# A change to a kernel

A Trainium2 kernel in raw Bass. Each change is traced through the code before it is run; then its result is given, and at the end why.

## The inputs

From the reference program:

~~~python
kernel_name = 'mk_cond_seq_d1_seqx_r4_7ba63e'
_drawn_inputs = setup_inputs
def setup_inputs(seed: int=0):
    np.random.seed(seed)
    _w = jnp.asarray
    def _rec_inputs():
        import jax
        import jax.numpy as jnp
        _rk = jax.random.key(seed)
        x = -0.0003482 + 1 * jax.random.normal(jax.random.fold_in(_rk, 1), (32, 256, 288), jnp.float32)
        _lenS = 256 - jax.random.randint(jax.random.fold_in(_rk, 7), (32,), 0, max(1, 256 // 4) + 1, jnp.int32)
        _lenS2 = 256 - jax.random.randint(jax.random.fold_in(_rk, 8), (32,), 0, max(1, 256 // 4) + 1, jnp.int32)
        cond_1152 = 0.00257642 + 1.0011 * jax.random.normal(jax.random.fold_in(_rk, 11), (32, 288), jnp.float32)
        return (x, cond_1152)
    x, cond_1152 = _rec_inputs()
    def _L0_cond_setup():
        import jax, jax.numpy as jnp
        import numpy as np
        from jax.scipy.linalg import expm
        N, D, COND_DIM = (288, 64, 288)
        B, T = (16, 256)
        def _rotation(cond, W, b):
            v = jax.nn.silu(cond) @ W.T + b
            iu, ju = jnp.triu_indices(D, k=1)
            A = jnp.zeros((cond.shape[0], D, D), dtype=v.dtype)
            A = A.at[:, iu, ju].set(v).at[:, ju, iu].set(-v)
            return expm(A)
        key = jax.random.key(seed)
        k1, k2, k3, k4, k5 = jax.random.split(key, 5)
        x = jax.random.normal(k1, (B, T, N), dtype=jnp.float32)
        cond = jax.random.normal(k2, (B, COND_DIM), dtype=jnp.float32)
        P = jax.random.normal(k3, (N, D), dtype=jnp.float32)
        n_skew = D * (D - 1) // 2
        bound = 1.0 / np.sqrt(COND_DIM)
        W = jax.random.uniform(k4, (n_skew, COND_DIM), minval=-bound, maxval=bound, dtype=jnp.float32)
        b = jax.random.uniform(k5, (n_skew,), minval=-bound, maxval=bound, dtype=jnp.float32)
        return {'x': x, 'cond': cond, 'P': P, 'W': W, 'b': b}
    _L0_cond_all = _L0_cond_setup()
    _L0_cond_in = {k: v for k, v in _L0_cond_all.items() if k in ('P', 'W', 'b')}
    del _L0_cond_all
    return {'x': x, 'cond_1152': cond_1152, 'L0_cond_P': _L0_cond_in['P'], 'L0_cond_W': _L0_cond_in['W'], 'L0_cond_b': _L0_cond_in['b']}
def setup_inputs(seed=0):
    import zlib
    import numpy as np
    out = dict(_drawn_inputs(seed))
    spreads = {}
    factors = {}
    for name, (base, spread) in spreads.items():
        noise = np.random.default_rng([zlib.crc32(name.encode()), seed]).standard_normal(out[name].shape)
        drawn = base * np.exp(spread * noise) if base else spread * noise
        out[name] = jnp.asarray(drawn.astype(out[name].dtype))
    for name, factor in factors.items():
        out[name] = (out[name] * factor).astype(out[name].dtype)
    return out
~~~

## The kernel

This version passes the check below. Parts that the changes do not touch are left out, as marked.

~~~python
from contextlib import ExitStack
import concourse.bass as bass
from concourse import mybir
F32 = mybir.dt.float32
F32R = mybir.dt.float32r
BF16 = mybir.dt.bfloat16
I32 = mybir.dt.int32
ALU = mybir.AluOpType
ACT = mybir.ActivationFunctionType
AX = mybir.AxisListType
NB = 32
T = 256
N = 288
D = 64
NC = 3
KC = N // NC
GB = 2
NG = NB // GB
BT = GB * T
NQ = NB // 2
PG = 4
NPG = NQ // PG
Q = 32
JH = Q // 2
IDLE_START, IDLE_G, IDLE_N0, IDLE_N, IDLE_S, IDLE_F = 20, 4, 3, 1, 1, 6
LEVELS = 3
EXTRA = 10
NORM_LIMIT = 21.0
NEWTON = 6
SWEEPS = 12
GENERAL_NEWTON = 24
NEWTON_TOL = 1e-4
SIGN_MARGIN = 256.0
C2, C3, C4, C5, C6 = 0.0416666571657677, 0.00138887393400706, 2.479333172713527e-05, 2.734932968796656e-07, 1.8413557053625046e-09
S1, S2, S3, S4, S5 = 0.166666591359001, 0.008333188068671657, 0.00019832099913381806, 2.7302947877662567e-06, 2.1809401449776777e-08
def rotation_kernel(nc, xb, cond, pc, pt, wd, bd, out):
    with ExitStack() as ctx:
        def sb(name, shape, dt=F32):
            return ctx.enter_context(nc.sbuf_tensor(name, shape, dt))
        def sem(name):
            return ctx.enter_context(nc.semaphore(name))
        x = sb("x", [KC, NG, NC, BT])
        def at_room(*tensors):
            with ExitStack() as room:
                return [room.enter_context(nc.sbuf_tensor(name, shape, dt)) for name, shape, dt in tensors]
        wq, xs = at_room(("wq", [KC + 1, NC, JH, 4 * Q], F32), ("xs", [KC, 2, NC, 2, BT], F32R))
        pair = [128, NQ, 2, D]
        bdz, bdz2, zz, r1, sc, zb = at_room(
            ("bdz", [128, NQ, 128], F32), ("bdz2", [128, NQ, 128], F32),
            ("zz", pair, F32), ("r1", pair, F32), ("sc", pair, F32), ("zb", pair, F32))
        zz_flat, r1_flat = (t[:, :, :, :].rearrange("p q k d -> p (q k d)") for t in (zz, r1))
        v1, v2, tri1, tri2 = (zz_flat[:, k:k + 512].rearrange("p (q j) -> p q j", q=NQ) for k in range(0, 2048, 512))
        tri3, tri4 = (r1_flat[:, k:k + 512].rearrange("p (q j) -> p q j", q=NQ) for k in range(0, 1024, 512))
        fh, em, tmp, fl, ys = at_room(
            ("fh", [128, NB, 2, D], F32R), ("em", [128, NQ, D], F32), ("tmp", [KC, 2, BT], F32),
            ("fl", [128, NB, 2, D], F32R), ("ys", [128, 2, 2, BT], F32R))
# ... lines 57 to 71 left out
        onesm = sb("onesm", [128, 128])
        upm = sb("upm", [128, Q])
        lom = sb("lom", [128, Q])
        ups = sb("ups", [128, Q])
        los = sb("los", [128, Q])
# ... lines 77 to 87 left out
        ul = sb("ul", [D, 2 * D])
# ... lines 89 to 102 left out
        vsq = sb("vsq", [128, JH, NB])
        vss = sb("vss", [128, NB])
        cnt = sb("cnt", [128, 1])
        nfac = sb("nfac", [128, 1])
        fac = sb("fac", [128, 1])
        more = sb("more", [1, 1], I32)
        bdb = sb("bdb", [128, NQ, 128])
        wst = sb("wst", [128, 2, BT], F32R)
        ps = [ctx.enter_context(nc.psum_tensor(f"ps{i}", [128, 512], F32)) for i in range(8)]
        pq = ps[0:2]
        py = ps[2:4]
        pe_ = ps[4:8]
        out_banks = (pe_[0], pe_[1], pq[0]), (pq[1], pe_[2], pe_[3])
        p_in, pt_in, c_in = sem("p_in"), sem("pt_in"), sem("c_in")
        w_in = [sem(f"w_in{i}") for i in range(4)]
        b_in = sem("b_in")
        x_in = [sem("x_in0"), sem("x_in1")]
# ... lines 120 to 124 left out
        dv = sem("dv")
        g_ps, gdiag, groot = sem("g_ps"), sem("gdiag"), sem("groot")
        qr_mm, qr_sb = sem("qr_mm"), sem("qr_sb")
        y_mm, y_sb = sem("y_mm"), sem("y_sb")
        v_mm, b_sb = sem("v_mm"), sem("b_sb")
        vsq_done, vss_sb, vss_mm, v1_sb, v2_sb = sem("vsq_done"), sem("vss_sb"), sem("vss_mm"), sem("v1_sb"), sem("v2_sb")
        fac_sb = sem("fac_sb")
        p_hi, p_lo, x_hi, x_lo_pool, x_lo_dve = sem("p_hi"), sem("p_lo"), sem("x_hi"), sem("x_lo_pool"), sem("x_lo_dve")
        bd0, bdz_clear = sem("bd0"), sem("bdz_clear")
        flags = sem("flags")
        st_mm, st_sb = sem("st_mm"), sem("st_sb")
        ex_mm = sem("ex_mm")
        ex_act, ex_dve, ex_pool = sem("ex_act"), sem("ex_dve"), sem("ex_pool")
# ... lines 138 to 142 left out
        y_hi, y_lo_dve, y_lo_pool = sem("y_hi"), sem("y_lo_dve"), sem("y_lo_pool")
        w_mm, w_hi, w_lo = sem("w_mm"), sem("w_hi"), sem("w_lo")
        o_mm, o_dve, o_act, o_pool = sem("o_mm"), sem("o_dve"), sem("o_act"), sem("o_pool")
# ... lines 146 to 148 left out
        def _(sp):
            sp.dma_start(pcs[:, :, :], pc).then_inc(p_in, 16)
            sp.dma_start(pts[:, :], pt).then_inc(pt_in, 16)
            sp.dma_start(cnd[:, :, :], cond).then_inc(c_in, 16)
            sp.dma_start(x[:, 0, :, :], xb[0, :, :, :]).then_inc(x_in[0], 16)
            sp.dma_start(x[:, 1, :, :], xb[1, :, :, :]).then_inc(x_in[1], 16)
            sp.dma_start(wq[KC:KC + 1, 0, :, :], bd).then_inc(b_in, 16)
            WQ = JH // 4
            for k in range(4):
                for r in range(2):
                    g = 2 + 2 * k + r
                    sp.wait_ge(x_in[r], 16 * (k + 1))
                    sp.dma_start(x[:, g, :, :], xb[g, :, :, :]).then_inc(x_in[r], 16)
                sp.dma_start(wq[0:KC, :, k * WQ:(k + 1) * WQ, :], wd[:, :, k * WQ:(k + 1) * WQ, :]).then_inc(w_in[k], 16)
            for k in range(4, NG // 2 - 1):
                for r in range(2):
                    g = 2 + 2 * k + r
                    sp.wait_ge(x_in[r], 16 * (k + 1))
                    sp.dma_start(x[:, g, :, :], xb[g, :, :, :]).then_inc(x_in[r], 16)
            for g in range(NG):
                sp.wait_ge(o_dve, 2 * g + 2)
                sp.wait_ge(o_pool, g + 1)
                sp.dma_start(out[g, :, :, :], x[:, g, :, :]).then_inc(stored, 16)
            sp.wait_ge(stored, 16 * NG)
        @block.gpsimd
        def _(pool):
            n = [0]
            def link(ins):
                n[0] += 1
                ins.then_inc(pool_chain, 1)
                pool.wait_ge(pool_chain, n[0])
# ... lines 180 to 203 left out
            link(nc.gpsimd.memset(colm[:, 0:D], 1.0))
            link(nc.gpsimd.memset(colm[:, D:2 * D], 0.0))
            link(nc.gpsimd.memset(onesm[:, :], 1.0))
            nc.gpsimd.memset(silu[KC:KC + 1, :, :], 1.0).then_inc(masks, 1)
            with pool.Fori(0, NG // 2) as h:
                for r in range(2):
                    pool.wait_ge(x_hi, h * 2 + (r + 1))
                    nc.gpsimd.tensor_tensor(xs[:, r, 0:2, 1, :], x[:, bass.ds(h * 2 + r, 1), 0:2, :].rearrange("p a c t -> p (a c) t"),
                                            xs[:, r, 0:2, 0, :].bitcast(F32), ALU.subtract).then_inc(x_lo_pool, 1)
            nc.gpsimd.memset(bdb[:, :, :], 0.0).then_inc(bdz_clear, 1)
            pool.wait_ge(v_mm, 1)
            nc.gpsimd.memset(bdz[:, :, :], 0.0)
            nc.gpsimd.memset(bdz2[:, :, :], 0.0).then_inc(bdz_clear, 1)
            with pool.Fori(0, LEVELS + 1) as lv:
                for g in range(NPG):
                    qs = slice(g * PG, (g + 1) * PG)
                    pool.wait_ge(ex_dve, lv * NPG + (3 * NPG + g + 1))
                    nc.gpsimd.tensor_tensor(bdb[0:D, qs, 0:D], sc[0:D, qs, 1, :],
                                            onesm[0:D, 0:D].rearrange("p (a d) -> p a d", a=1).to_broadcast([D, PG, D]),
                                            ALU.mult).then_inc(ex_pool, 1)
            for g in range(-1, NG):
                if g % 2 == 0 and g + 1 < NG:
                    pool.wait_ge(y_hi, g + 2)
                    nc.gpsimd.tensor_tensor(ys[:, 1, 1, :], y[:, g + 1, :], ys[:, 1, 0, :].bitcast(F32),
                                            ALU.subtract).then_inc(y_lo_pool, 1)
                if g >= 1:
                    k = g - 1
                    pool.wait_ge(o_act, k + 1)
                    nc.gpsimd.tensor_tensor(x[:, k, 2, :], x[:, k, 2, :], tmp[:, k % 2, :], ALU.add).then_inc(o_pool, 1)
            pool.wait_ge(o_act, NG)
            nc.gpsimd.tensor_tensor(x[:, NG - 1, 2, :], x[:, NG - 1, 2, :], tmp[:, (NG - 1) % 2, :], ALU.add).then_inc(o_pool, 1)
        def f_twice(k):
            return pe_[k][:, :].rearrange("p (b a d) -> p b a d", b=8, a=1).to_broadcast([128, 8, 2, D])
        @block.scalar
        def _(act):
            act.wait_ge(c_in, 16)
            nc.scalar.activation(cexp[:, :, :], cnd[:, :, :], ACT.Exp, scale=-1.0).then_inc(exp_done, 1)
            act.wait_ge(gdiag, 1)
            nc.scalar.activation(small[:, 1:2], small[:, 0:1], ACT.Sqrt).then_inc(groot, 1)
            act.wait_ge(p_in, 16)
            nc.scalar.activation(phl[:, :, 0, :], pcs[:, :, :], ACT.Copy).then_inc(p_hi, 1)
            for r in range(2):
                act.wait_ge(x_in[r], 16)
                nc.scalar.activation(xs[:, r, :, 0, :], x[:, r, :, :], ACT.Copy).then_inc(x_hi, 1)
            with act.Fori(0, NG // 2 - 1) as h:
                for r in range(2):
                    act.wait_ge(y_mm, h * 2 + (r + 1))
                    nc.scalar.activation(y[:, bass.ds(h * 2 + r, 1), :].rearrange("p a t -> p (a t)"),
                                         py[r][:, :], ACT.Copy).then_inc(y_sb, 1)
                    act.wait_ge(x_in[r], h * 16 + 32)
                    nc.scalar.activation(xs[:, r, :, 0, :], x[:, bass.ds(h * 2 + (2 + r), 1), :, :].rearrange("p a c t -> p (a c) t"),
                                         ACT.Copy).then_inc(x_hi, 1)
            for g in (NG - 2, NG - 1):
                act.wait_ge(y_mm, g + 1)
                nc.scalar.activation(y[:, g, :], py[g % 2][:, :], ACT.Copy).then_inc(y_sb, 1)
            act.wait_ge(v_mm, 1)
            nc.scalar.activation(vsq[:, :, :].rearrange("p j b -> p (j b)"), pe_[0][:, :], ACT.Square).then_inc(vsq_done, 1)
            act.wait_ge(fac_sb, 1)
            act.wait_ge(v1_sb, 4)
            for h in range(2):
                nc.scalar.activation(zb[h * D:h * D + Q, :, 1, Q:D], v1[h * D + Q:(h + 1) * D, :, :], ACT.Copy,
                                     scale=fac[h * D + Q:(h + 1) * D, 0:1]).then_inc(b_sb, 1)
            act.wait_ge(v2_sb, 1)
            for h in range(2):
                nc.scalar.activation(zb[h * D + Q:(h + 1) * D, :, 1, 0:Q], v2[h * D + Q:(h + 1) * D, :, :], ACT.Copy,
# ... lines 269 to 289 left out
            def y_high(g):
                if g >= 2:
                    act.wait_ge(w_mm, g - 1)
                nc.scalar.activation(ys[:, g % 2, 0, :], y[:, g, :], ACT.Copy).then_inc(y_hi, 1)
            act.wait_ge(em_sb, 1)
            y_high(0)
            def f_high(k):
                act.wait_ge(f_mm, k + 1)
                nc.scalar.activation(fh[:, k * 8:(k + 1) * 8, :, :], f_twice(k), ACT.Copy).then_inc(f_hi, 1)
            f_high(0)
            f_high(1)
            for g in range(NG + 1):
                if g + 1 < NG:
                    y_high(g + 1)
                if g < NG:
                    act.wait_ge(w_mm, g + 1)
                    if g >= 2:
                        act.wait_ge(o_mm, 3 * (g - 1))
                    nc.scalar.activation(wst[:, g % 2, :], py[g % 2][:, :], ACT.Copy).then_inc(w_hi, 1)
                if g in (1, 2):
                    f_high(g + 1)
                if g >= 1:
                    k = g - 1
                    act.wait_ge(o_mm, 3 * k + 3)
                    if k >= 2:
                        act.wait_ge(o_pool, k - 1)
# ... lines 316 to 344 left out
        def q1_pe(mmsem):
            nc.tensor.matmul(pq[1][0:D, 0:D], pts[:, 0:D], xx[:, 0:D], start=True, stop=True)
            nc.tensor.matmul(pq[1][0:D, D:2 * D], xx[:, 0:D], pts[:, 0:D], start=True, stop=True).then_inc(mmsem, 1)
        def q1_dve(v, mmsem, k, sbsem, dvsem, base):
            v.wait_ge(mmsem, k)
            nc.vector.tensor_copy(qq[:, :], pq[1][0:D, 0:2 * D]).then_inc(dvsem, 1)
            v.wait_ge(dvsem, base + 1)
            nc.vector.tensor_tensor_reduce(out=junk[:, 0:D], in0=qq[:, 0:D], in1=ident[0:D, 0:D], scale=0.5, scalar=-0.5,
                                           op0=ALU.mult, op1=ALU.add, accum_out=qh[:, 0:1]).then_inc(dvsem, 1)
            v.wait_ge(dvsem, base + 2)
            nc.vector.memset(ul[:, :], 0.0).then_inc(sbsem, 1)
        def sweep_pe(pe, mmsem, sbsem, k):
            pe.wait_ge(sbsem, k)
            nc.tensor.matmul(pq[0][:, D:2 * D], ul[:, :], ul[:, D:2 * D], start=True, stop=True)
            nc.tensor.matmul(pq[0][0:D, 0:D], ul[:, D:2 * D], ul[:, 0:D], start=True, stop=True).then_inc(mmsem, 1)
        def x_low(v, g, r):
            v.wait_ge(x_hi, g + 1)
            src = x[:, g, 2, :] if isinstance(g, int) else x[:, bass.ds(g, 1), 2, :].rearrange("p a t -> p (a t)")
            nc.vector.tensor_tensor(xs[:, r, 2, 1, :], src, xs[:, r, 2, 0, :].bitcast(F32), ALU.subtract).then_inc(x_lo_dve, 1)
        SWEEP_DV = 5
        def sweep_dve(v, mmsem, k, sbsem, dvsem, base, dst):
            v.wait_ge(mmsem, k)
            nc.vector.tensor_tensor_reduce(out=junk[:, 0:D], in0=pq[0][0:D, 0:D], in1=ident[0:D, 0:D],
                                           scale=-0.5, scalar=qh[:, 0:1], op0=ALU.mult, op1=ALU.add,
                                           accum_out=hp[:, 0:1]).then_inc(dvsem, 1)
            nc.vector.tensor_tensor(cc[:, :], qq[:, :], pq[0][0:D, 0:2 * D], ALU.subtract).then_inc(dvsem, 1)
            v.wait_ge(dvsem, base + 1)
            nc.vector.scalar_tensor_tensor(out=uh[:, :], in0=hp[:, :], scalar=-0.5, in1=hp[:, :],
                                           op0=ALU.is_ge, op1=ALU.add).then_inc(dvsem, 1)
            v.wait_ge(dvsem, base + 2)
            nc.vector.tensor_scalar(cl[:, :], cc[:, :], 4.0, -4.0, ALU.min, ALU.max).then_inc(dvsem, 1)
            v.wait_ge(dvsem, base + 3)
            nc.vector.reciprocal(ur[:, :], uh[:, :]).then_inc(dvsem, 1)
            v.wait_ge(dvsem, base + 4)
            nc.vector.tensor_tensor(dst[:, 0:D], cl[:, 0:D], su[:, :], ALU.mult)
            v.wait_ge(dvsem, base + 5)
            nc.vector.scalar_tensor_tensor(out=dst[:, D:2 * D], in0=cl[:, D:2 * D], scalar=ur[:, 0:1],
                                           in1=suh[:, :], op0=ALU.mult, op1=ALU.mult).then_inc(sbsem, 1)
        GEN_STEPS = D * GENERAL_NEWTON
        GEN_X = 3 * GEN_STEPS + 1
# ... lines 385 to 409 left out
        def _(v):
            count = [0]
            def out_(ins):
                ins.then_inc(dv, 1)
                count[0] += 1
                return count[0]
            def start_x():
                for h in range(2):
                    last = nc.vector.tensor_scalar(xx[:, h * D:(h + 1) * D], ident[0:D, 0:D], small[:, 2:3], None, ALU.mult)
                return last
# ... lines 420 to 446 left out
            k = 3 * NEWTON + 1
            q1_dve(v, qr_mm, k, qr_sb, dv, count[0])
            count[0] += 2
            base = count[0]
            with_x = (NG - NEWTON) // 2
            with v.Fori(0, with_x) as i:
                for r in range(2):
                    sweep_dve(v, qr_mm, i * 2 + (k + 1 + r), qr_sb, dv, i * (2 * SWEEP_DV) + (base + r * SWEEP_DV), ul)
                    x_low(v, i * 2 + (NEWTON + r), r)
            with v.Fori(2 * with_x, SWEEPS) as i:
                sweep_dve(v, qr_mm, i + (k + 1), qr_sb, dv, i * SWEEP_DV + base, ul)
            count[0] += SWEEPS * SWEEP_DV
            k += SWEEPS + 1
            sweep_dve(v, qr_mm, k, qr_sb, dv, count[0], ul2)
            count[0] += SWEEP_DV
            v.wait_ge(qr_sb, k + 1)
            v.wait_ge(dv, out_(nc.vector.tensor_tensor(junk[:, :], ul[:, :], ul2[:, :], ALU.subtract)))
            v.wait_ge(dv, out_(nc.vector.tensor_scalar(small[:, 4:5], hp[:, :], 2.0, 1.0, ALU.mult, ALU.add)))
            v.wait_ge(dv, out_(nc.vector.tensor_reduce(small[:, 5:6], junk[:, :], AX.X, ALU.max, apply_absolute_value=True)))
            v.wait_ge(dv, out_(nc.vector.tensor_scalar(stats[:, 1:2], small[:, 5:6], SIGN_MARGIN, None, ALU.mult)))
            nc.vector.tensor_reduce(stats[:, 2:3], small[:, 4:5], AX.X, ALU.max, apply_absolute_value=True, negate=True).then_inc(st_sb, 1)
            v.wait_ge(st_mm, 1)
# ... lines 469 to 490 left out
            v.wait_ge(uu_mm, 1)
            nc.vector.tensor_scalar(uuh[:, :], pq[1][:, 0:N], sg[:, 0:1], None, ALU.mult).then_inc(uu_sb, 1)
            v.wait_ge(uu_sb, 1)
            nc.vector.scalar_tensor_tensor(out=uul[:, :], in0=pq[1][:, 0:N], scalar=sg[:, 0:1], in1=uuh[:, :].bitcast(F32),
                                           op0=ALU.mult, op1=ALU.subtract).then_inc(uu_sb, 1)
            v.wait_ge(vsq_done, 1)
            nc.vector.tensor_reduce(vss[:, :], vsq[:, :, :].rearrange("p j b -> p b j"), AX.X, ALU.add).then_inc(vss_sb, 1)
            for jh in range(2):
                for h in range(2):
                    src = pe_[0][jh * D:(jh + 1) * D, :].rearrange("p (j b) -> p b j", j=JH)
                    nc.vector.tensor_copy(v1[h * D:(h + 1) * D, :, jh * JH:(jh + 1) * JH],
                                          src[:, h * NQ:(h + 1) * NQ, :]).then_inc(v1_sb, 1)
            v.wait_ge(v1_sb, 4)
            nc.vector.transpose(v2[:, :, :].rearrange("p q j -> p (q j)"), v1[:, :, :].rearrange("p q j -> p (q j)")).then_inc(v2_sb, 1)
            v.wait_ge(vss_mm, 1)
            v.wait_ge(dv, out_(nc.vector.tensor_reduce(cnt[:, :], pe_[1][:, 0:NB], AX.X, ALU.max)))
            nc.vector.tensor_scalar(more[0:1, 0:1], cnt[0:1, :], NORM_LIMIT ** 2, None, ALU.is_gt).then_inc(flags, 1)
            v.wait_ge(dv, out_(nc.vector.tensor_scalar(fac[:, :], cnt[:, :], NORM_LIMIT ** 2, (2.0 ** -EXTRA - 1.0) * 2.0 ** -LEVELS,
                                                       ALU.is_gt, ALU.mult)))
            v.wait_ge(dv, out_(nc.vector.tensor_scalar(fac[:, :], fac[:, :], 2.0 ** -LEVELS, None, ALU.add)))
            nc.vector.tensor_scalar(nfac[:, :], fac[:, :], -1.0, None, ALU.mult).then_inc(fac_sb, 1)
            nc.vector.tensor_scalar(ups[:, :], upm[:, :], fac[:, 0:1], None, ALU.mult)
            v.wait_ge(dv, out_(nc.vector.tensor_scalar(los[:, :], lom[:, :], fac[:, 0:1], None, ALU.mult)))
            v.wait_ge(v2_sb, 1)
            v.wait_ge(y_mm, NG)
            for dst, src, mask in ((tri1, v1, ups), (tri2, v2, los), (tri3, v2, ups), (tri4, v1, los)):
                last = out_(nc.vector.tensor_tensor(dst[:, :, :], src[:, :, :],
                                                    mask[:, :].rearrange("p (a j) -> p a j", a=1).to_broadcast([128, NQ, Q]), ALU.mult))
            v.wait_ge(dv, last)
            for h in range(2):
                rows, other = slice(h * D, h * D + Q), slice(h * D + Q, (h + 1) * D)
                nc.vector.tensor_tensor(zb[rows, :, 1, 0:Q], tri1[rows, :, :], tri2[rows, :, :], ALU.subtract).then_inc(b_sb, 1)
                nc.vector.tensor_tensor(zb[other, :, 1, Q:D], tri3[rows, :, :], tri4[rows, :, :], ALU.subtract).then_inc(b_sb, 1)
            v.wait_ge(b_sb, 8)
            v.wait_ge(bdz_clear, 1)
            for h in range(2):
                last = nc.vector.tensor_copy(bdb[h * D:(h + 1) * D, :, h * D:(h + 1) * D], zb[h * D:(h + 1) * D, :, 1, :])
            last.then_inc(bd0, 1)
            def diag_from_psum(dst, g, scale):
                qs = slice(g * PG, (g + 1) * PG)
                for h in range(2):
                    last = nc.vector.tensor_scalar(
                        dst[h * D:(h + 1) * D, qs, h * D:(h + 1) * D],
                        pe_[g][h * D:(h + 1) * D, 0:PG * D].rearrange("p (q d) -> p q d", q=PG), scale, None, ALU.mult)
                return last
# ... lines 536 to 573 left out
            with v.Fori(0, LEVELS) as lv:
                for g in range(NPG):
# ... lines 576 to 578 left out
                    nc.vector.scalar_tensor_tensor(out=sc[:, qs, 1, :], in0=sc[:, qs, 1, :], scalar=2.0, in1=pg[:, :, 0, :],
                                                   op0=ALU.mult, op1=ALU.add).then_inc(ex_dve, 1)
            v.wait_ge(ex_act, (3 + LEVELS) * NPG)
            v.wait_ge(ex_pool, (1 + LEVELS) * NPG)
            v.wait_ge(ex_dve, (4 + LEVELS) * NPG)
            deeper = v.value_load(more[0:1, 0:1], min_val=0, max_val=1)
            with v.If(deeper):
                with v.Fori(0, EXTRA) as lv:
                    for g in range(NPG):
# ... lines 588 to 599 left out
            nc.vector.scalar_tensor_tensor(out=em[:, :, :], in0=sc[:, :, 0, :], scalar=-0.5, in1=sc[:, :, 1, :],
                                           op0=ALU.mult, op1=ALU.add).then_inc(em_sb, 1)
            def f_low(k):
                v.wait_ge(f_hi, k + 1)
                nc.vector.tensor_tensor(fl[:, k * 8:(k + 1) * 8, :, :], f_twice(k), fh[:, k * 8:(k + 1) * 8, :, :].bitcast(F32),
                                        ALU.subtract).then_inc(f_lo, 1)
            for g in range(NG + 1):
                if g < NG and g % 2 == 0:
                    v.wait_ge(y_hi, g + 1)
                    nc.vector.tensor_tensor(ys[:, 0, 1, :], y[:, g, :], ys[:, 0, 0, :].bitcast(F32), ALU.subtract).then_inc(y_lo_dve, 1)
                if g == 0:
                    f_low(0)
                    f_low(1)
                if g < NG:
                    v.wait_ge(w_hi, g + 1)
                    nc.vector.tensor_tensor(wst[D:128, g % 2, :], py[g % 2][D:128, :], wst[D:128, g % 2, :].bitcast(F32),
                                            ALU.subtract).then_inc(w_lo, 1)
                if g in (1, 2):
                    f_low(g + 1)
                if g >= 1:
                    for c in range(2):
                        v.wait_ge(o_mm, 3 * (g - 1) + c + 1)
                        nc.vector.tensor_tensor(x[:, g - 1, c, :], out_banks[(g - 1) % 2][c][0:KC, :], x[:, g - 1, c, :], ALU.add).then_inc(o_dve, 1)
        @block.tensor
        def _(pe):
            def keep_clock(n, bank=pe_[3]):
                for _ in range(n):
                    nc.tensor.matmul(bank[:, :], idle[:, 0:128], idle[:, :], start=True, stop=True)
# ... lines 628 to 631 left out
                last = nc.tensor.matmul(pq[0][0:D, 0:D], pcs[:, c, :], pcs[:, c, :], start=(c == 0), stop=(c == NC - 1))
            last.then_inc(g_ps, 1)
            def y_part(g, r, c, k):
                if k == 0 and c == 0:
                    pe.wait_ge(x_lo_pool, g + 1)
                    if not isinstance(g, int) or g >= 2:
                        pe.wait_ge(y_sb, g - 1)
                if k == 0 and c == 2:
                    pe.wait_ge(x_lo_dve, g + 1)
                ins = nc.tensor.matmul(py[r][:, :], phl[:, c, :, :].rearrange("p k d -> p (k d)"), xs[:, r, c, k, :],
                                       start=(c == 0 and k == 0), stop=(c == NC - 1 and k == 1))
                if c == NC - 1 and k == 1:
                    ins.then_inc(y_mm, 1)
            def y_chunk(g, r, c):
                for k in range(2):
                    y_part(g, r, c, k)
            def block_fill(g, r):
                it = iter(range(NC))
                def fill():
                    y_chunk(g, r, next(it))
                    keep_clock(IDLE_N)
                return fill
            def v_column(j):
                if j % (JH // 4) == 0:
                    pe.wait_ge(w_in[j // (JH // 4)], 16)
                for c in range(NC):
                    kc = KC + 1 if c == 0 else KC
                    last = nc.tensor.matmul(pe_[0][:, j * NB:(j + 1) * NB], wq[0:kc, c, j, :],
                                            silu[0:kc, c, :], start=(c == 0), stop=(c == NC - 1))
                if j == JH - 1:
                    last.then_inc(v_mm, 1)
# ... lines 663 to 678 left out
            for j in range(SWEEPS):
                sweep_pe(pe, qr_mm, qr_sb, k + 1 + j)
                if j + NEWTON - 1 < NG:
                    for c in range(NC):
                        y_chunk(j + NEWTON - 1, (j + NEWTON - 1) % 2, c)
                for _ in range(JH * (j + 1) // SWEEPS - JH * j // SWEEPS):
                    v_column(next(columns))
                keep_clock(IDLE_S)
            k += SWEEPS + 1
            sweep_pe(pe, qr_mm, qr_sb, k)
            pe.wait_ge(st_sb, 1)
# ... lines 690 to 696 left out
            pe.wait_ge(final, 1)
            nc.tensor.matmul(pq[1][:, 0:N], xd[:, :, :].rearrange("p k d -> p (k d)"), pts[:, :],
                             start=True, stop=True).then_inc(uu_mm, 1)
            pe.wait_ge(vss_sb, 1)
            nc.tensor.matmul(pe_[1][:, 0:NB], onesm[:, :], vss[:, :], start=True, stop=True).then_inc(vss_mm, 1)
            def products(g, left, right, done, idle_after=0):
                if idle_after:
                    keep_clock(idle_after)
                for q in range(PG):
                    p = g * PG + q
                    last = nc.tensor.matmul(pe_[g][:, q * 2 * D:(q + 1) * 2 * D], left[:, p, :],
                                            right[:, p, :, :].rearrange("p k d -> p (k d)"), start=True, stop=True)
                last.then_inc(done, 1)
# ... lines 710 to 722 left out
            with pe.Fori(0, LEVELS) as lv:
                for g in range(NPG):
                    pe.wait_ge(ex_act, lv * NPG + (2 * NPG + g + 1))
                    pe.wait_ge(ex_pool, lv * NPG + (g + 1))
                    products(g, bdb, sc, ex_mm)
            pe.wait_ge(ex_pool, NPG * (1 + LEVELS))
            pe.wait_ge(ex_act, (3 + LEVELS) * NPG)
            pe.wait_ge(flags, 2)
            deeper = pe.value_load(more[0:1, 0:1], min_val=0, max_val=1)
            with pe.If(deeper):
                for g in range(NPG):
# ... lines 734 to 781 left out
def kernel(x, cond_1152, L0_cond_P, L0_cond_W, L0_cond_b):
# ... lines 783 to 787 left out
    P = np.asarray(L0_cond_P)
# ... lines 789 to 796 left out
    W = np.asarray(L0_cond_W)
# ... lines 798 to 801 left out
    args = [nc.dram_tensor(k, a.shape, mybir.dt.from_np(a.dtype), kind="ExternalInput").ap() for k, a in arrays.items()]
    out = nc.dram_tensor("out", xb.shape, F32, kind="ExternalOutput").ap()
# ... lines 804 to 808 left out
~~~

## The check

Each version is built for the chip and then run in the instruction-level simulator with its race detector on. The run must end, and the outputs must be finite and agree with the reference within bounds. A version can fail by a data race, a semaphore race, a deadlock, NaN or inf, wrong values, a read of memory that it has not written, or a refusal by the build. The simulator fills memory that was never written with NaN and refuses most reads of bytes that still belong to an earlier tile.

## Change 1, to the kernel above

~~~diff
--- before.py
+++ after.py
@@ -22,11 +22,12 @@
 NPG = NQ // PG
 Q = 32
 JH = Q // 2
-IDLE_START, IDLE_G, IDLE_N0, IDLE_N, IDLE_S, IDLE_F = 20, 4, 3, 1, 1, 6
+IDLE_START, IDLE_G, IDLE_N0, IDLE_N, IDLE_S, IDLE_S2, IDLE_F = 6, 4, 3, 1, 0, 2, 3
 LEVELS = 3
 EXTRA = 10
 NORM_LIMIT = 21.0
 NEWTON = 6
+V_SWEEPS = 8
 SWEEPS = 12
 GENERAL_NEWTON = 24
 NEWTON_TOL = 1e-4
@@ -45,12 +46,11 @@
                 return [room.enter_context(nc.sbuf_tensor(name, shape, dt)) for name, shape, dt in tensors]
         wq, xs = at_room(("wq", [KC + 1, NC, JH, 4 * Q], F32), ("xs", [KC, 2, NC, 2, BT], F32R))
         pair = [128, NQ, 2, D]
-        bdz, bdz2, zz, r1, sc, zb = at_room(
-            ("bdz", [128, NQ, 128], F32), ("bdz2", [128, NQ, 128], F32),
-            ("zz", pair, F32), ("r1", pair, F32), ("sc", pair, F32), ("zb", pair, F32))
-        zz_flat, r1_flat = (t[:, :, :, :].rearrange("p q k d -> p (q k d)") for t in (zz, r1))
-        v1, v2, tri1, tri2 = (zz_flat[:, k:k + 512].rearrange("p (q j) -> p q j", q=NQ) for k in range(0, 2048, 512))
-        tri3, tri4 = (r1_flat[:, k:k + 512].rearrange("p (q j) -> p q j", q=NQ) for k in range(0, 1024, 512))
+        bdz, zb, zz, r1, sc, bdz2 = at_room(
+            ("bdz", [128, NQ, 128], F32), ("zb", pair, F32), ("zz", pair, F32),
+            ("r1", pair, F32), ("sc", pair, F32), ("bdz2", [128, NQ, 128], F32))
+        flat = zz[:, :, :, :].rearrange("p q k d -> p (q k d)")
+        v1, v2, tri1, tri2 = (flat[:, k:k + 512].rearrange("p (q j) -> p q j", q=NQ) for k in range(0, 2048, 512))
         fh, em, tmp, fl, ys = at_room(
             ("fh", [128, NB, 2, D], F32R), ("em", [128, NQ, D], F32), ("tmp", [KC, 2, BT], F32),
             ("fl", [128, NB, 2, D], F32R), ("ys", [128, 2, 2, BT], F32R))
@@ -107,12 +107,14 @@
         fac = sb("fac", [128, 1])
         more = sb("more", [1, 1], I32)
         bdb = sb("bdb", [128, NQ, 128])
+        (vtri,) = at_room(("vtri", [128, 1024], F32))
+        tri3, tri4 = (vtri[:, k * 512:(k + 1) * 512].rearrange("p (q j) -> p q j", q=NQ) for k in range(2))
         wst = sb("wst", [128, 2, BT], F32R)
         ps = [ctx.enter_context(nc.psum_tensor(f"ps{i}", [128, 512], F32)) for i in range(8)]
         pq = ps[0:2]
         py = ps[2:4]
         pe_ = ps[4:8]
-        out_banks = (pe_[0], pe_[1], pq[0]), (pq[1], pe_[2], pe_[3])
+        out_banks = (pe_[0], pq[0], pq[1]), (pe_[1], pe_[2], pe_[3])
         p_in, pt_in, c_in = sem("p_in"), sem("pt_in"), sem("c_in")
         w_in = [sem(f"w_in{i}") for i in range(4)]
         b_in = sem("b_in")
@@ -125,13 +127,13 @@
         dv = sem("dv")
         g_ps, gdiag, groot = sem("g_ps"), sem("gdiag"), sem("groot")
         qr_mm, qr_sb = sem("qr_mm"), sem("qr_sb")
-        y_mm, y_sb = sem("y_mm"), sem("y_sb")
+        xs_used, y_sb = sem("xs_used"), sem("y_sb")
         v_mm, b_sb = sem("v_mm"), sem("b_sb")
         vsq_done, vss_sb, vss_mm, v1_sb, v2_sb = sem("vsq_done"), sem("vss_sb"), sem("vss_mm"), sem("v1_sb"), sem("v2_sb")
         fac_sb = sem("fac_sb")
         p_hi, p_lo, x_hi, x_lo_pool, x_lo_dve = sem("p_hi"), sem("p_lo"), sem("x_hi"), sem("x_lo_pool"), sem("x_lo_dve")
         bd0, bdz_clear = sem("bd0"), sem("bdz_clear")
-        flags = sem("flags")
+        flags, more_sb = sem("flags"), sem("more_sb")
         st_mm, st_sb = sem("st_mm"), sem("st_sb")
         ex_mm = sem("ex_mm")
         ex_act, ex_dve, ex_pool = sem("ex_act"), sem("ex_dve"), sem("ex_pool")
@@ -204,15 +206,17 @@
             link(nc.gpsimd.memset(colm[:, 0:D], 1.0))
             link(nc.gpsimd.memset(colm[:, D:2 * D], 0.0))
             link(nc.gpsimd.memset(onesm[:, :], 1.0))
+            link(nc.gpsimd.memset(bdb[:, :, :], 0.0))
             nc.gpsimd.memset(silu[KC:KC + 1, :, :], 1.0).then_inc(masks, 1)
             with pool.Fori(0, NG // 2) as h:
                 for r in range(2):
-                    pool.wait_ge(x_hi, h * 2 + (r + 1))
-                    nc.gpsimd.tensor_tensor(xs[:, r, 0:2, 1, :], x[:, bass.ds(h * 2 + r, 1), 0:2, :].rearrange("p a c t -> p (a c) t"),
-                                            xs[:, r, 0:2, 0, :].bitcast(F32), ALU.subtract).then_inc(x_lo_pool, 1)
-            nc.gpsimd.memset(bdb[:, :, :], 0.0).then_inc(bdz_clear, 1)
+                    for c in range(2):
+                        pool.wait_ge(x_hi, h * 6 + (3 * r + c + 1))
+                        nc.gpsimd.tensor_tensor(xs[:, r, c, 1, :], x[:, bass.ds(h * 2 + r, 1), c, :].rearrange("p a t -> p (a t)"),
+                                                xs[:, r, c, 0, :].bitcast(F32), ALU.subtract).then_inc(x_lo_pool, 1)
             pool.wait_ge(v_mm, 1)
-            nc.gpsimd.memset(bdz[:, :, :], 0.0)
+            nc.gpsimd.memset(bdz[:, :, :], 0.0).then_inc(bdz_clear, 1)
+            pool.wait_ge(xs_used, 3 * NG)
             nc.gpsimd.memset(bdz2[:, :, :], 0.0).then_inc(bdz_clear, 1)
             with pool.Fori(0, LEVELS + 1) as lv:
                 for g in range(NPG):
@@ -221,17 +225,15 @@
                     nc.gpsimd.tensor_tensor(bdb[0:D, qs, 0:D], sc[0:D, qs, 1, :],
                                             onesm[0:D, 0:D].rearrange("p (a d) -> p a d", a=1).to_broadcast([D, PG, D]),
                                             ALU.mult).then_inc(ex_pool, 1)
-            for g in range(-1, NG):
-                if g % 2 == 0 and g + 1 < NG:
-                    pool.wait_ge(y_hi, g + 2)
-                    nc.gpsimd.tensor_tensor(ys[:, 1, 1, :], y[:, g + 1, :], ys[:, 1, 0, :].bitcast(F32),
-                                            ALU.subtract).then_inc(y_lo_pool, 1)
-                if g >= 1:
-                    k = g - 1
-                    pool.wait_ge(o_act, k + 1)
-                    nc.gpsimd.tensor_tensor(x[:, k, 2, :], x[:, k, 2, :], tmp[:, k % 2, :], ALU.add).then_inc(o_pool, 1)
-            pool.wait_ge(o_act, NG)
-            nc.gpsimd.tensor_tensor(x[:, NG - 1, 2, :], x[:, NG - 1, 2, :], tmp[:, (NG - 1) % 2, :], ALU.add).then_inc(o_pool, 1)
+            def y_low_odd(g):
+                pool.wait_ge(y_hi, g + 1)
+                nc.gpsimd.tensor_tensor(ys[:, 1, 1, :], y[:, g, :], ys[:, 1, 0, :].bitcast(F32), ALU.subtract).then_inc(y_lo_pool, 1)
+            y_low_odd(1)
+            for k in range(NG):
+                if k % 2 == 0 and k + 3 < NG:
+                    y_low_odd(k + 3)
+                pool.wait_ge(o_act, k + 1)
+                nc.gpsimd.tensor_tensor(x[:, k, 2, :], x[:, k, 2, :], tmp[:, k % 2, :], ALU.add).then_inc(o_pool, 1)
         def f_twice(k):
             return pe_[k][:, :].rearrange("p (b a d) -> p b a d", b=8, a=1).to_broadcast([128, 8, 2, D])
         @block.scalar
@@ -244,20 +246,22 @@
             nc.scalar.activation(phl[:, :, 0, :], pcs[:, :, :], ACT.Copy).then_inc(p_hi, 1)
             for r in range(2):
                 act.wait_ge(x_in[r], 16)
-                nc.scalar.activation(xs[:, r, :, 0, :], x[:, r, :, :], ACT.Copy).then_inc(x_hi, 1)
+                for c in range(NC):
+                    nc.scalar.activation(xs[:, r, c, 0, :], x[:, r, c, :], ACT.Copy).then_inc(x_hi, 1)
             with act.Fori(0, NG // 2 - 1) as h:
                 for r in range(2):
-                    act.wait_ge(y_mm, h * 2 + (r + 1))
+                    act.wait_ge(x_in[r], h * 16 + 32)
+                    for c in range(NC):
+                        act.wait_ge(xs_used, h * 6 + (3 * r + c + 1))
+                        nc.scalar.activation(xs[:, r, c, 0, :], x[:, bass.ds(h * 2 + (2 + r), 1), c, :].rearrange("p a t -> p (a t)"),
+                                             ACT.Copy).then_inc(x_hi, 1)
                     nc.scalar.activation(y[:, bass.ds(h * 2 + r, 1), :].rearrange("p a t -> p (a t)"),
                                          py[r][:, :], ACT.Copy).then_inc(y_sb, 1)
-                    act.wait_ge(x_in[r], h * 16 + 32)
-                    nc.scalar.activation(xs[:, r, :, 0, :], x[:, bass.ds(h * 2 + (2 + r), 1), :, :].rearrange("p a c t -> p (a c) t"),
-                                         ACT.Copy).then_inc(x_hi, 1)
-            for g in (NG - 2, NG - 1):
-                act.wait_ge(y_mm, g + 1)
-                nc.scalar.activation(y[:, g, :], py[g % 2][:, :], ACT.Copy).then_inc(y_sb, 1)
             act.wait_ge(v_mm, 1)
             nc.scalar.activation(vsq[:, :, :].rearrange("p j b -> p (j b)"), pe_[0][:, :], ACT.Square).then_inc(vsq_done, 1)
+            for g in (NG - 2, NG - 1):
+                act.wait_ge(xs_used, 3 * g + 3)
+                nc.scalar.activation(y[:, g, :], py[g % 2][:, :], ACT.Copy).then_inc(y_sb, 1)
             act.wait_ge(fac_sb, 1)
             act.wait_ge(v1_sb, 4)
             for h in range(2):
@@ -296,18 +300,21 @@
             def f_high(k):
                 act.wait_ge(f_mm, k + 1)
                 nc.scalar.activation(fh[:, k * 8:(k + 1) * 8, :, :], f_twice(k), ACT.Copy).then_inc(f_hi, 1)
+            y_high(1)
             f_high(0)
-            f_high(1)
             for g in range(NG + 1):
-                if g + 1 < NG:
-                    y_high(g + 1)
                 if g < NG:
                     act.wait_ge(w_mm, g + 1)
                     if g >= 2:
                         act.wait_ge(o_mm, 3 * (g - 1))
                     nc.scalar.activation(wst[:, g % 2, :], py[g % 2][:, :], ACT.Copy).then_inc(w_hi, 1)
-                if g in (1, 2):
-                    f_high(g + 1)
+                if g + 2 < NG:
+                    y_high(g + 2)
+                if g == 0:
+                    f_high(1)
+                if g == 1:
+                    f_high(2)
+                    f_high(3)
                 if g >= 1:
                     k = g - 1
                     act.wait_ge(o_mm, 3 * k + 3)
@@ -358,7 +365,7 @@
             nc.tensor.matmul(pq[0][:, D:2 * D], ul[:, :], ul[:, D:2 * D], start=True, stop=True)
             nc.tensor.matmul(pq[0][0:D, 0:D], ul[:, D:2 * D], ul[:, 0:D], start=True, stop=True).then_inc(mmsem, 1)
         def x_low(v, g, r):
-            v.wait_ge(x_hi, g + 1)
+            v.wait_ge(x_hi, g * 3 + 3)
             src = x[:, g, 2, :] if isinstance(g, int) else x[:, bass.ds(g, 1), 2, :].rearrange("p a t -> p (a t)")
             nc.vector.tensor_tensor(xs[:, r, 2, 1, :], src, xs[:, r, 2, 0, :].bitcast(F32), ALU.subtract).then_inc(x_lo_dve, 1)
         SWEEP_DV = 5
@@ -447,18 +454,61 @@
             k = 3 * NEWTON + 1
             q1_dve(v, qr_mm, k, qr_sb, dv, count[0])
             count[0] += 2
+            def v_out(jh):
+                for h in range(2):
+                    src = pe_[0][jh * D:(jh + 1) * D, :].rearrange("p (j b) -> p b j", j=JH)
+                    nc.vector.tensor_copy(v1[h * D:(h + 1) * D, :, jh * JH:(jh + 1) * JH],
+                                          src[:, h * NQ:(h + 1) * NQ, :]).then_inc(v1_sb, 1)
+            def v_first():
+                v.wait_ge(vsq_done, 1)
+                nc.vector.tensor_reduce(vss[:, :], vsq[:, :, :].rearrange("p j b -> p b j"), AX.X, ALU.add).then_inc(vss_sb, 1)
+            def v_second():
+                v.wait_ge(v_mm, 1)
+                v_out(0)
+                v_out(1)
+            def v_transposed():
+                v.wait_ge(v1_sb, 4)
+                nc.vector.transpose(v2[:, :, :].rearrange("p q j -> p (q j)"), v1[:, :, :].rearrange("p q j -> p (q j)")).then_inc(v2_sb, 1)
+            def v_scale():
+                v.wait_ge(vss_mm, 1)
+                v.wait_ge(dv, out_(nc.vector.tensor_reduce(cnt[:, :], pe_[1][:, 0:NB], AX.X, ALU.max)))
+                nc.vector.tensor_scalar(more[0:1, 0:1], cnt[0:1, :], NORM_LIMIT ** 2, None, ALU.is_gt).then_inc(more_sb, 1)
+                v.wait_ge(dv, out_(nc.vector.tensor_scalar(fac[:, :], cnt[:, :], NORM_LIMIT ** 2, (2.0 ** -EXTRA - 1.0) * 2.0 ** -LEVELS,
+                                                           ALU.is_gt, ALU.mult)))
+                v.wait_ge(dv, out_(nc.vector.tensor_scalar(fac[:, :], fac[:, :], 2.0 ** -LEVELS, None, ALU.add)))
+                nc.vector.tensor_scalar(nfac[:, :], fac[:, :], -1.0, None, ALU.mult).then_inc(fac_sb, 1)
+                nc.vector.tensor_scalar(ups[:, :], upm[:, :], fac[:, 0:1], None, ALU.mult)
+                out_(nc.vector.tensor_scalar(los[:, :], lom[:, :], fac[:, 0:1], None, ALU.mult))
+            behind = [v_second, v_first, v_transposed, v_scale]
             base = count[0]
-            with_x = (NG - NEWTON) // 2
-            with v.Fori(0, with_x) as i:
+            with v.Fori(0, V_SWEEPS // 2) as i:
                 for r in range(2):
                     sweep_dve(v, qr_mm, i * 2 + (k + 1 + r), qr_sb, dv, i * (2 * SWEEP_DV) + (base + r * SWEEP_DV), ul)
                     x_low(v, i * 2 + (NEWTON + r), r)
-            with v.Fori(2 * with_x, SWEEPS) as i:
-                sweep_dve(v, qr_mm, i + (k + 1), qr_sb, dv, i * SWEEP_DV + base, ul)
-            count[0] += SWEEPS * SWEEP_DV
+            count[0] += V_SWEEPS * SWEEP_DV
+            for i in range(V_SWEEPS, SWEEPS):
+                sweep_dve(v, qr_mm, k + 1 + i, qr_sb, dv, count[0], ul)
+                count[0] += SWEEP_DV
+                if NEWTON + i < NG:
+                    x_low(v, NEWTON + i, i % 2)
+                behind[i - V_SWEEPS]()
             k += SWEEPS + 1
             sweep_dve(v, qr_mm, k, qr_sb, dv, count[0], ul2)
             count[0] += SWEEP_DV
+            v.wait_ge(dv, count[0])
+            v.wait_ge(v2_sb, 1)
+            for dst, src, mask in ((tri1, v1, ups), (tri2, v2, los), (tri3, v2, ups), (tri4, v1, los)):
+                last = out_(nc.vector.tensor_tensor(dst, src,
+                                                    mask[:, :].rearrange("p (a j) -> p a j", a=1).to_broadcast([128, NQ, Q]), ALU.mult))
+            v.wait_ge(dv, last)
+            for h in range(2):
+                rows, other = slice(h * D, h * D + Q), slice(h * D + Q, (h + 1) * D)
+                nc.vector.tensor_tensor(zb[rows, :, 1, 0:Q], tri1[rows, :, :], tri2[rows, :, :], ALU.subtract).then_inc(b_sb, 1)
+                nc.vector.tensor_tensor(zb[other, :, 1, Q:D], tri3[rows, :, :], tri4[rows, :, :], ALU.subtract).then_inc(b_sb, 1)
+            v.wait_ge(b_sb, 8)
+            for h in range(2):
+                last = nc.vector.tensor_copy(bdb[h * D:(h + 1) * D, :, h * D:(h + 1) * D], zb[h * D:(h + 1) * D, :, 1, :])
+            last.then_inc(bd0, 1)
             v.wait_ge(qr_sb, k + 1)
             v.wait_ge(dv, out_(nc.vector.tensor_tensor(junk[:, :], ul[:, :], ul2[:, :], ALU.subtract)))
             v.wait_ge(dv, out_(nc.vector.tensor_scalar(small[:, 4:5], hp[:, :], 2.0, 1.0, ALU.mult, ALU.add)))
@@ -493,39 +543,6 @@
             v.wait_ge(uu_sb, 1)
             nc.vector.scalar_tensor_tensor(out=uul[:, :], in0=pq[1][:, 0:N], scalar=sg[:, 0:1], in1=uuh[:, :].bitcast(F32),
                                            op0=ALU.mult, op1=ALU.subtract).then_inc(uu_sb, 1)
-            v.wait_ge(vsq_done, 1)
-            nc.vector.tensor_reduce(vss[:, :], vsq[:, :, :].rearrange("p j b -> p b j"), AX.X, ALU.add).then_inc(vss_sb, 1)
-            for jh in range(2):
-                for h in range(2):
-                    src = pe_[0][jh * D:(jh + 1) * D, :].rearrange("p (j b) -> p b j", j=JH)
-                    nc.vector.tensor_copy(v1[h * D:(h + 1) * D, :, jh * JH:(jh + 1) * JH],
-                                          src[:, h * NQ:(h + 1) * NQ, :]).then_inc(v1_sb, 1)
-            v.wait_ge(v1_sb, 4)
-            nc.vector.transpose(v2[:, :, :].rearrange("p q j -> p (q j)"), v1[:, :, :].rearrange("p q j -> p (q j)")).then_inc(v2_sb, 1)
-            v.wait_ge(vss_mm, 1)
-            v.wait_ge(dv, out_(nc.vector.tensor_reduce(cnt[:, :], pe_[1][:, 0:NB], AX.X, ALU.max)))
-            nc.vector.tensor_scalar(more[0:1, 0:1], cnt[0:1, :], NORM_LIMIT ** 2, None, ALU.is_gt).then_inc(flags, 1)
-            v.wait_ge(dv, out_(nc.vector.tensor_scalar(fac[:, :], cnt[:, :], NORM_LIMIT ** 2, (2.0 ** -EXTRA - 1.0) * 2.0 ** -LEVELS,
-                                                       ALU.is_gt, ALU.mult)))
-            v.wait_ge(dv, out_(nc.vector.tensor_scalar(fac[:, :], fac[:, :], 2.0 ** -LEVELS, None, ALU.add)))
-            nc.vector.tensor_scalar(nfac[:, :], fac[:, :], -1.0, None, ALU.mult).then_inc(fac_sb, 1)
-            nc.vector.tensor_scalar(ups[:, :], upm[:, :], fac[:, 0:1], None, ALU.mult)
-            v.wait_ge(dv, out_(nc.vector.tensor_scalar(los[:, :], lom[:, :], fac[:, 0:1], None, ALU.mult)))
-            v.wait_ge(v2_sb, 1)
-            v.wait_ge(y_mm, NG)
-            for dst, src, mask in ((tri1, v1, ups), (tri2, v2, los), (tri3, v2, ups), (tri4, v1, los)):
-                last = out_(nc.vector.tensor_tensor(dst[:, :, :], src[:, :, :],
-                                                    mask[:, :].rearrange("p (a j) -> p a j", a=1).to_broadcast([128, NQ, Q]), ALU.mult))
-            v.wait_ge(dv, last)
-            for h in range(2):
-                rows, other = slice(h * D, h * D + Q), slice(h * D + Q, (h + 1) * D)
-                nc.vector.tensor_tensor(zb[rows, :, 1, 0:Q], tri1[rows, :, :], tri2[rows, :, :], ALU.subtract).then_inc(b_sb, 1)
-                nc.vector.tensor_tensor(zb[other, :, 1, Q:D], tri3[rows, :, :], tri4[rows, :, :], ALU.subtract).then_inc(b_sb, 1)
-            v.wait_ge(b_sb, 8)
-            v.wait_ge(bdz_clear, 1)
-            for h in range(2):
-                last = nc.vector.tensor_copy(bdb[h * D:(h + 1) * D, :, h * D:(h + 1) * D], zb[h * D:(h + 1) * D, :, 1, :])
-            last.then_inc(bd0, 1)
             def diag_from_psum(dst, g, scale):
                 qs = slice(g * PG, (g + 1) * PG)
                 for h in range(2):
@@ -581,6 +598,7 @@
             v.wait_ge(ex_act, (3 + LEVELS) * NPG)
             v.wait_ge(ex_pool, (1 + LEVELS) * NPG)
             v.wait_ge(ex_dve, (4 + LEVELS) * NPG)
+            v.wait_ge(more_sb, 1)
             deeper = v.value_load(more[0:1, 0:1], min_val=0, max_val=1)
             with v.If(deeper):
                 with v.Fori(0, EXTRA) as lv:
@@ -603,23 +621,28 @@
                 v.wait_ge(f_hi, k + 1)
                 nc.vector.tensor_tensor(fl[:, k * 8:(k + 1) * 8, :, :], f_twice(k), fh[:, k * 8:(k + 1) * 8, :, :].bitcast(F32),
                                         ALU.subtract).then_inc(f_lo, 1)
+            def y_low(g):
+                v.wait_ge(y_hi, g + 1)
+                nc.vector.tensor_tensor(ys[:, 0, 1, :], y[:, g, :], ys[:, 0, 0, :].bitcast(F32), ALU.subtract).then_inc(y_lo_dve, 1)
+            y_low(0)
+            f_low(0)
             for g in range(NG + 1):
-                if g < NG and g % 2 == 0:
-                    v.wait_ge(y_hi, g + 1)
-                    nc.vector.tensor_tensor(ys[:, 0, 1, :], y[:, g, :], ys[:, 0, 0, :].bitcast(F32), ALU.subtract).then_inc(y_lo_dve, 1)
-                if g == 0:
-                    f_low(0)
-                    f_low(1)
                 if g < NG:
                     v.wait_ge(w_hi, g + 1)
                     nc.vector.tensor_tensor(wst[D:128, g % 2, :], py[g % 2][D:128, :], wst[D:128, g % 2, :].bitcast(F32),
                                             ALU.subtract).then_inc(w_lo, 1)
-                if g in (1, 2):
-                    f_low(g + 1)
+                if g == 0:
+                    f_low(1)
                 if g >= 1:
                     for c in range(2):
                         v.wait_ge(o_mm, 3 * (g - 1) + c + 1)
-                        nc.vector.tensor_tensor(x[:, g - 1, c, :], out_banks[(g - 1) % 2][c][0:KC, :], x[:, g - 1, c, :], ALU.add).then_inc(o_dve, 1)
+                        nc.vector.tensor_tensor(x[:, g - 1, c, :], out_banks[(g - 1) % 2][c][0:KC, :], x[:, g - 1, c, :],
+                                                ALU.add).then_inc(o_dve, 1)
+                if g == 1:
+                    f_low(2)
+                    f_low(3)
+                if g % 2 == 0 and g + 2 < NG:
+                    y_low(g + 2)
         @block.tensor
         def _(pe):
             def keep_clock(n, bank=pe_[3]):
@@ -632,16 +655,16 @@
                 last = nc.tensor.matmul(pq[0][0:D, 0:D], pcs[:, c, :], pcs[:, c, :], start=(c == 0), stop=(c == NC - 1))
             last.then_inc(g_ps, 1)
             def y_part(g, r, c, k):
-                if k == 0 and c == 0:
-                    pe.wait_ge(x_lo_pool, g + 1)
-                    if not isinstance(g, int) or g >= 2:
-                        pe.wait_ge(y_sb, g - 1)
+                if k == 0 and c == 0 and g >= 2:
+                    pe.wait_ge(y_sb, g - 1)
+                if k == 0 and c < 2:
+                    pe.wait_ge(x_lo_pool, 2 * g + c + 1)
                 if k == 0 and c == 2:
                     pe.wait_ge(x_lo_dve, g + 1)
                 ins = nc.tensor.matmul(py[r][:, :], phl[:, c, :, :].rearrange("p k d -> p (k d)"), xs[:, r, c, k, :],
                                        start=(c == 0 and k == 0), stop=(c == NC - 1 and k == 1))
-                if c == NC - 1 and k == 1:
-                    ins.then_inc(y_mm, 1)
+                if k == 1:
+                    ins.then_inc(xs_used, 1)
             def y_chunk(g, r, c):
                 for k in range(2):
                     y_part(g, r, c, k)
@@ -681,9 +704,13 @@
                 if j + NEWTON - 1 < NG:
                     for c in range(NC):
                         y_chunk(j + NEWTON - 1, (j + NEWTON - 1) % 2, c)
-                for _ in range(JH * (j + 1) // SWEEPS - JH * j // SWEEPS):
-                    v_column(next(columns))
-                keep_clock(IDLE_S)
+                if j < V_SWEEPS:
+                    for _ in range(JH * (j + 1) // V_SWEEPS - JH * j // V_SWEEPS):
+                        v_column(next(columns))
+                if j == V_SWEEPS + 2:
+                    pe.wait_ge(vss_sb, 1)
+                    nc.tensor.matmul(pe_[1][:, 0:NB], onesm[:, :], vss[:, :], start=True, stop=True).then_inc(vss_mm, 1)
+                keep_clock(IDLE_S if j < V_SWEEPS else IDLE_S2)
             k += SWEEPS + 1
             sweep_pe(pe, qr_mm, qr_sb, k)
             pe.wait_ge(st_sb, 1)
@@ -697,8 +724,6 @@
             pe.wait_ge(final, 1)
             nc.tensor.matmul(pq[1][:, 0:N], xd[:, :, :].rearrange("p k d -> p (k d)"), pts[:, :],
                              start=True, stop=True).then_inc(uu_mm, 1)
-            pe.wait_ge(vss_sb, 1)
-            nc.tensor.matmul(pe_[1][:, 0:NB], onesm[:, :], vss[:, :], start=True, stop=True).then_inc(vss_mm, 1)
             def products(g, left, right, done, idle_after=0):
                 if idle_after:
                     keep_clock(idle_after)
@@ -727,7 +752,7 @@
                     products(g, bdb, sc, ex_mm)
             pe.wait_ge(ex_pool, NPG * (1 + LEVELS))
             pe.wait_ge(ex_act, (3 + LEVELS) * NPG)
-            pe.wait_ge(flags, 2)
+            pe.wait_ge(more_sb, 1)
             deeper = pe.value_load(more[0:1, 0:1], min_val=0, max_val=1)
             with pe.If(deeper):
                 for g in range(NPG):
~~~

### Trace

1. Hunks in order.
 - Constants: idle counts change; `V_SWEEPS = 8` is new.
 - Rooms: `bdz, zb, zz, r1, sc, bdz2` is the new order; `tri3`/`tri4` move to `vtri`, in the space then taken by `wst`.
 - `out_banks` is regrouped.
 - Semaphores: `y_mm` becomes `xs_used` (per g and c); `more_sb` is split from `flags`.
 - Pool: the `bdb` memset moves early, lows go per chunk, `bdz2` is cleared after `xs_used`, and the tail is reordered.
 - ACT: `x_hi` per chunk; Square moves before the last two y copies; `y_high`/`f_high` are reordered.
 - DVE: the v work moves behind sweeps 8..11; the tri/zb/bdb block follows the last sweep.
 - DVE tail: `y_low`, `f_low` are reordered.
 - PE: `y_part` waits, v columns within 8 sweeps, the vss matmul at j = 10, the wait on `more_sb`.

2. Rooms, bytes per partition. `wq` is 3*16*128*4 = 24576 and `xs` is 2*3*2*512*4 = 24576. Each new tensor is 8192. So bdz 0, zb 8192, zz 16384 lie under `wq`; r1 24576, sc 32768, bdz2 40960 lie under `xs`. `v1`, `v2`, `tri1`, `tri2` fill zz. Their first writer is `v_second`, after `v.wait_ge(v_mm, 1)`; v_mm rises on the last read of `wq`. `bdz` is cleared after `v_mm`, and `bdz2` after `xs_used` 48 = 3*NG. That alias is ordered.

3. Later room: fh 0..16384, em to 20480, tmp to 24576, fl to 40960, ys to 49152. ys now covers bdz2 rather than zb, and fh covers bdz and zb. `y_high(0)` follows `em_sb`, the end of the exponential; `f_high` follows `f_mm`. `vtri` is 4096 bytes, equal to `wst`; `wst` is written after `w_mm`, far past the tri reads. No growth arises.

4. `bdb` memset: does dropping `v.wait_ge(bdz_clear, 1)` unorder it from the DVE copies? `link` makes Pool wait for it before its later x lows. PE waits `x_lo_pool` before y matmuls, which precede v_mm, which DVE awaits. That chain covers the dropped wait.

5. `xs` traffic. First trip h=0, r=0: ACT waits x_in[0] >= 32 (g=2), xs_used 1, 2, 3, then overwrites chunks 0..2 and copies py[0]. Middle h=3, r=1: xs_used 22..24, which are g=7's counts. Last h=6, r=1: 40..42, g=13. Pool waits `x_hi` h*6+3r+c+1 and PE waits `x_lo_pool` 2g+c+1; at g=15, c=1 that is 32, Pool's total. `x_low` waits 3g+3. Each hi overwrite follows a PE use that followed the low. y(15) needs y_sb 14, made in the Fori, before Square. Nothing circles.

6. `g >= 2` without the integer test: the printed sweep call uses Python integers; the newton calls are partly left out and are not judged.

7. Sweeps on DVE. The Fori does i=0..7 with x_low g=6..13; then i=8 and 9 take g=14 and 15, r=i%2. Each sweep adds five to `dv`, and `count[0]` follows. `v_scale` adds four counted increments before the last sweep, whose base includes them. Columns: 2 per sweep for 8 sweeps = 16, so v_mm rises at j=7.

8. Could the vss exchange deadlock? DVE i=9 gives vss_sb after `vsq_done`; PE waits vss_sb at j=10, after issuing sweep 10; DVE i=11 waits vss_mm. ACT's Square needs only v_mm and the Fori end (xs_used 42, PE j=8). Progress holds. `b_sb` reaches 4 from ACT plus 4 from DVE = 8.

9. `behind = [v_second, v_first, v_transposed, v_scale]`: who else touches `pe_[0]` during `v_second`? The removed block ran `v.wait_ge(vsq_done, 1)` before the copies out of `pe_[0]`. Now `v_second` has only `v.wait_ge(v_mm, 1)`, and `v_first` with vsq_done comes one sweep later. ACT has `act.wait_ge(v_mm, 1)` and then Square of `pe_[0][:, :]`, all 128 partitions. DVE copies rows 0..63 and 64..127 of the same bank.

10. Does another chain order the two? DVE before `v_second` has waited x_hi >= 45, which ACT posts for g=14 in h=6, r=0. ACT still has to copy y(12), three chunks of g=15 and y(13), then Square. No later ACT count is awaited by DVE before its copies, and ACT waits on nothing that the copies increment (`v1_sb` comes after Square). The pair is unordered.

11. Can they overlap? After PE's sweep 8, DVE runs the sweep's chain, x_low(14), then four copies. ACT waits for y(13), behind sweep 8 on PE, then does three 512-element chunks, y(13) and Square. Both arrive within the same few operations. The Trainium skill's PSUM page says two engines on one bank and quadrant collide, ScalarE read against VectorE read included, with wrong data for the readers. There is no data hazard in the ordinary sense, as both only read.

12. `more`: DVE increments `more_sb`; DVE and PE wait for 1 before value_load. Other users of `flags` may sit in left-out lines; not judged.

13. Output tail: act g=0 does wst, y_high(2), f_high(1); g=1 does wst, y_high(3), f_high(2), f_high(3), then waits o_mm 3. Pool's y_low_odd(3) needs y_hi 4, posted before o_act 1. DVE's f_low(2), f_low(3) need f_hi 4, posted before that o_mm wait. o(0) takes pe_[0], pq[0], pq[1]; o(1) takes pe_[1..3]. The PE side is left out, but the printed sides do not block.

14. Weighing: aliasing, counts and progress hold in the printed lines. The one open pair is Square against the v1 copies on `pe_[0]`, which lost its vsq_done order. Values would be right if the check ignores read against read, so a pass remains possible. The forecast is a reported PSUM bank conflict.

Verdict before the run: it fails with a data race (chance of passing: 45 in 100).

### Result

The version failed with a data race.

~~~text
PsumBankConflict: PSUM bank conflict (core 0): Activation READ(ps4) and the earlier DVE READ(ps4) both use PSUM bank 4, partitions 0-31, and nothing orders them: the earlier instruction is DVE instruction #124 and engine Activation is only synchronized with DVE instructions through #113.
Prior Instruction I-862 : DVE TensorCopy out=[dt.float32@zz_set+131072:[[2048, 64], [32, 16], [1, 16]]] in=[dt.float32@ps4_set+16:[[512, 64], [1, 16], [32, 16]]]  update:S[v1_sb]++1
Current Instruction I-445 : ACT Activation wait:S[v_mm]>=1 out=[dt.float32@vsq_set:[[512, 128], [1, 512]]] in=[dt.float32@ps4_set:[[512, 128], [1, 512]], 0, 1, 0] func=ActivationFunctionType.Square  update:S[vsq_done]++1
~~~

## Trying a fix

Steps 9 to 11 found this fault: ps4 is `pe_[0]`, the prior instruction is the first `v_out` copy into `v1`, the current one is Square, and both hang on `v_mm` alone. The repair makes the copies wait for `vsq_done`, which already follows `v_mm`.

~~~diff
--- before.py
+++ after.py
@@ -464,5 +464,5 @@
                 nc.vector.tensor_reduce(vss[:, :], vsq[:, :, :].rearrange("p j b -> p b j"), AX.X, ALU.add).then_inc(vss_sb, 1)
             def v_second():
-                v.wait_ge(v_mm, 1)
+                v.wait_ge(vsq_done, 1)
                 v_out(0)
                 v_out(1)
~~~

The copies now follow Square's completion, and through Square they still follow `v_mm`, so the reuse of `wq` stays covered. The risk is a stall at i=8: Square needs `xs_used` 42, from g=13 at j=8, whose lows and `qr_sb` DVE has already posted, as it has for sweep 9. No circle arises and no count changes. Left-out users of `flags` and the left-out PE tail could still hide a second fault. Chance of passing: 82 in 100.

The patched version passed the check.

The run confirms the new order, on the simulator only; the patched version was not run on a chip. It cures the fault. By the waits in the code, swapping `behind`'s first two entries would order the two reads too, though that was not run.

"the first `v_out` copy" is wrong: `ps4_set+16` is `h = 1`, the second. "whose lows and `qr_sb` DVE has already posted" is partly wrong: Pool posts chunks 0 and 1.

## Why change 1 failed

By the Trainium skill's PSUM page, two engines may not use one bank and quadrant at once, reads against reads included. Before the change, DVE's `v.wait_ge(vsq_done, 1)` stood ahead of both the reduction and the copies; splitting that block left the copies in front of it. On a chip the result could be wrong when the reads overlap: the page records `PSUM_COLLISION` and wrong data.

The trace in hindsight. The cause forecast is the one reported. Step 9 decided it, by noticing which wait `v_second` had lost; step 10 closed the search for another order. Both hold. The result settles the doubt in step 14: the check does count read against read. Step 6 (newton calls), step 12 (`flags`) and step 13 (the PE side of the output) rested on left-out lines; the run of the patched version, which keeps those lines, met no fault there.

To carry over. When a block that reads a PSUM bank is split and its parts are reordered, check that each part that uses the bank is still ordered with every other engine's access to the same bank and quadrant; reads by two engines there need an order as well.
